# A change to a kernel

A Trainium2 kernel in raw Bass. Each change is traced through the code before it is run; then its result is given, and at the end why.

## The inputs

The reference program's inputs, by name, type and shape:

~~~text
x: float32 [6250, 96]
src: int32 [200000]
dst: int32 [200000]
edge_attr_17: float32 [200000, 17]
edge_attr_32: float32 [200000, 32]
L0_gnn_W: float32 [96, 96]
L0_gnn_b: float32 [96]
L1_gnn_mW1: float32 [128, 96]
L1_gnn_mb1: float32 [96]
L1_gnn_mW2: float32 [96, 96]
L1_gnn_mb2: float32 [96]
L1_gnn_gW1: float32 [128, 96]
L1_gnn_gb1: float32 [96]
L1_gnn_gW2: float32 [96, 1]
L1_gnn_gb2: float32 [1]
L1_gnn_uW1: float32 [192, 96]
L1_gnn_ub1: float32 [96]
L1_gnn_uW2: float32 [96, 96]
L1_gnn_ub2: float32 [96]
L1_gnn_ln_g: float32 [96]
L1_gnn_ln_b: float32 [96]
L2_gnn_W1: float32 [96, 17]
L2_gnn_b1: float32 [96]
L2_gnn_W2: float32 [96, 96]
L2_gnn_b2: float32 [96]
L2_gnn_Ws: float32 [96, 96]
L2_gnn_bs: float32 [96]
L2_gnn_Wn: float32 [96, 96]
L2_gnn_bn: float32 [96]
L3_gnn_W_in: float32 [96, 96]
L3_gnn_b_in: float32 [96]
L3_gnn_gcn_W: float32 [3, 96, 96]
L3_gnn_gcn_b: float32 [3, 96]
L3_gnn_W_out: float32 [96, 96]
L3_gnn_b_out: float32 [96]
~~~

## The kernel

This version passes the check below. Parts that the changes do not touch are left out, as marked.

~~~python
import numpy as np
import concourse.bass as bass
from concourse import mybir
from contextlib import ExitStack
F32 = mybir.dt.float32
I32 = mybir.dt.int32
BF16 = mybir.dt.bfloat16
F16 = mybir.dt.float16
ALU = mybir.AluOpType
ACT = mybir.ActivationFunctionType
AX = mybir.AxisListType
SP, PE, DVE, POOL, ACTE = (mybir.EngineType.SP, mybir.EngineType.PE, mybir.EngineType.DVE,
                           mybir.EngineType.Pool, mybir.EngineType.Activation)
P = 128
N, D, E = 6250, 96, 200000
EA, EB = 32, 17
NB = -(-N // P)
NP = NB * P
FULL = N // P
REST = N - FULL * P
SC = 16
COLS = -(-(-(-E // P)) // SC) * SC
# ... lines 23 to 26 left out
G = 4
GPI = 6
TILES = (E + NB * (P - 1)) // P
Q = -(-TILES // G)
T = Q * G
PIECES = 5
CP = 80
PIECE = E // PIECES
COPIES = 2 * PIECES + 2
assert E % PIECES == 0 and PIECE % CP == 0 and Q % GPI > 0
KB = EB + 1
assert EA * G == P
# ... lines 39 to 60 stand in the diff
TT = -(-(T2 + 64) // P) * P
KC = -(-T2 // (4 * P)) * 4
TP = KC * P
OCN = 8
OC = COLS // OCN
HEAVY = 1024
HV = SN // HEAVY
# ... lines 68 to 76 stand in the diff
EPS = 1e-5
class Signal:
    def __init__(self, ctx, nc, name):
        self.sem = ctx.enter_context(nc.semaphore(name))
# ... lines 81 to 85 left out
def turns(eng, stages, n=Q, unroll=GPI):
    def place(i, s, lag):
        q = i * unroll + (s - lag)
        if isinstance(i, int) and not 0 <= q < n:
            return None
        return q, i if s >= lag else i - 1, (s - lag) % unroll
    def turn(i):
        for s in range(unroll):
            for work, *lags in stages:
                places = [place(i, s, lag) for lag in lags]
                if len(places) > 1 and any(places):
                    work(*places)
                elif places[0]:
                    work(*places[0])
    turn(0)
    with eng.Fori(1, n // unroll) as i:
        turn(i)
    turn(n // unroll)
    turn(n // unroll + 1)
def wait_past(eng, sem, base, q):
    if isinstance(q, int) and q <= 0:
        return
    eng.wait_ge(sem, base + q)
def graph_kernel(nc, x_in, src_in, dst_in, e17, e32, w):
    out_h = w["out"]
    top = ExitStack()
    with top:
        def sem(name):
            return Signal(top, nc, name)
        def sbuf(name, shape, dt=F32, ctx=top):
            return ctx.enter_context(nc.sbuf_tensor(name, shape, dt))
# ... lines 117 to 120 left out
        tab2_h = nc.dram_tensor("node_rows_wide", (NP, 2 * D), F32, kind="Internal").ap()
        tab_v = tab_h.rearrange("(b p) d -> p b d", p=P)
        tab2_v = tab2_h.rearrange("(b p) d -> p b d", p=P)
# ... lines 124 to 130 stand in the diff
        disorder = sbuf("disorder", [1, 1], I32)
        rdeg = sbuf("rdeg", [P, NB])
        dinv = sbuf("dinv", [P, NB])
        iota = sbuf("iota", [P, P])
# ... lines 135 to 142 left out
        zeros = sbuf("zeros", [P, ZR * EA])
# ... lines 144 to 163 left out
        heavy_to = sbuf("heavy_to", [P, HV])
# ... lines 165 to 173 left out
        lane_all = sbuf("lane_all", [P, T], F32, mid)
        loaded = sem("loaded")
        made = sem("made")
# ... lines 177 to 181 left out
        tables_in = sem("tables_in")
# ... lines 183 to 246 left out
        ends_hot = sem("ends_hot")
        block_mm = sem("block_mm")
        sent = sem("sent")
        ends_out = sem("ends_out")
        ends_in = sem("ends_in")
        emptied = sem("emptied")
        nothing = sem("nothing")
        panel_kept = sem("panel_kept")
# ... lines 255 to 260 stand in the diff
        rows_split = sem("rows_split")
        pair_done = sem("pair_done")
        pair_kept = [sem(f"pair_kept{k}") for k in range(2)]
# ... lines 264 to 269 left out
        def dyn(start, n):
            return bass.ds(start, n)
        sort_ctx = ExitStack()
        with sort_ctx:
            def tmp(name, shape, dt=F32):
                return sbuf(name, shape, dt, sort_ctx)
# ... lines 276 to 288 left out
            count = tmp("count", [P, NB])
# ... lines 290 to 294 left out
            total = tmp("total", [P, NB])
            HC = SC // 2
# ... lines 297 to 304 left out
            with nc.Block("sort") as block:
                @block.sync
                def _(sp):
                    sp.wait_ge(vec.sem, 3)
                    for t, a in ((dst_i, dst_in), (src_i, src_in)):
                        lanes = a[0:(P - 1) * COLS].rearrange("(p j) -> p j", j=COLS)
# ... lines 311 to 357 left out
                def _(g):
                    g.iota(iota[:, :], [[1, P]], base=0, channel_multiplier=0,
                           allow_small_or_imprecise_dtypes=True).then_inc(made.sem, 1)
                    g.iota(pos[:, :], [[1, COLS]], base=1, channel_multiplier=COLS,
                           allow_small_or_imprecise_dtypes=True).then_inc(made.sem, 1)
# ... lines 363 to 366 left out
                    g.affine_select(out=ident[:, :], in_=ident[:, :], compare_op=ALU.not_equal, fill=1.0,
                                    base=0, pattern=[[-1, P]], channel_multiplier=1).then_inc(made.sem, 1)
                    g.affine_select(out=before[:, :], in_=before[:, :], compare_op=ALU.is_gt, fill=0.0,
                                    base=0, pattern=[[1, P]], channel_multiplier=-1).then_inc(made.sem, 1)
                MADE = 7
# ... lines 372 to 413 left out
            with nc.Block("arrange") as block:
# ... lines 415 to 455 left out
                def _(v):
                    with v.If(is_unsorted(DVE)):
# ... lines 458 to 489 left out
                        def body(i, k):
                            cols = dyn(i * SC + k * HC, HC)
# ... lines 492 to 524 left out
        ADJ_MADE = 10
        adj_ctx = ExitStack()
        with adj_ctx:
            def tmp(name, shape, dt=F32):
                return sbuf(name, shape, dt, adj_ctx)
            spare = h1[:, :, :].rearrange("p a b -> p (a b)")
# ... lines 531 to 563 stand in the diff
                part_tile = accT[32:33, 0:TP].bitcast(I32)
                part_at = stmp("part_at", [P, KC], I32)
                run_i = stmp("run_i", [P, 4, HV], I32)
# ... lines 567 to 574 left out
                row_no = stmp("row_no", [NB, 2])
                cnt = stmp("cnt", [NB, NW])
                til_i = stmp("til_i", [NB, NW], I32)
                til = stmp("til", [NB, NW])
# ... lines 579 to 592 stand in the diff
                ps_n = ctx.enter_context(nc.psum_tensor("ps_tiles", [P, 2, 512], F32))
                block = ctx.enter_context(nc.Block("keys"))
                m0, v0 = MADE, vec.n
# ... lines 596 to 602 stand in the diff
                    g.iota(row_no[:, 0:1], [[0, 1]], base=0, channel_multiplier=1,
                           allow_small_or_imprecise_dtypes=True).then_inc(made.sem, 1)
                    g.wait_ge(made.sem, m0 + 5)
                    g.affine_select(out=before2[:, :], in_=before2[:, :], compare_op=ALU.is_gt, fill=0.0,
                                    base=0, pattern=[[1, NB]], channel_multiplier=-1).then_inc(made.sem, 1)
                    g.iota(tile_no, [[1, T]], base=0, channel_multiplier=0,
                           allow_small_or_imprecise_dtypes=True).then_inc(made.sem, 1)
# ... lines 610 to 616 stand in the diff
                    for w_no in range(NW + 1):
                        g.indirect_dma_start(
                            out=starts_h, out_offset=bass.IndirectOffsetOnAxis(ap=put_at[:, w_no:w_no + 1], axis=0),
                            in_=info[:, w_no, :], in_offset=None).then_inc(starts_put.sem, 16)
# ... lines 621 to 627 left out
                def step(v, ins):
                    ins.then_inc(sorted_step.sem, 1)
                    sorted_step.n += 1
                def settle(v):
                    v.wait_ge(sorted_step.sem, sorted_step.n)
                def link(v, ins):
                    step(v, ins)
                    settle(v)
# ... lines 636 to 660 left out
                def count_chunk(v, c):
                    cols = slice(c * OC, (c + 1) * OC)
                    if c:
# ... lines 664 to 680 stand in the diff
                        v.tensor_copy(totals[:, k:k + 1], totals[:, k:k + 1]).then_inc(prefix_go.sem, 1)
                        v.wait_ge(prefixed.sem, k + 1)
                        link(v, v.tensor_copy(prefix[:, 2 * k:2 * k + 2], ps_p[0:NB, 2 * k:2 * k + 2]))
# ... lines 684 to 693 left out
                    link(v, v.tensor_scalar(first_i[:, :], first_i[:, :], LOG_P, None, ALU.logical_shift_right))
                    step(v, v.tensor_copy(til[:, :], til_i[:, :]))
                    link(v, v.tensor_copy(cnt[:, :], first_i[:, :]))
# ... lines 697 to 707 stand in the diff
                    step(v, v.tensor_tensor(til_place[:, 0:NW], til_end[:, :], til[:, :], ALU.subtract))
                    link(v, v.tensor_tensor(til_place[:, NW:NW + 1], prefix[:, 3:4], row_no[:, 0:1], ALU.add))
# ... lines 710 to 735 stand in the diff
                    link(v, v.tensor_copy(tiles_f, tiles_i))
                    for end, size, start in ((t_end, tiles_f, t_start), (e_end, total, e_start)):
                        link(v, v.tensor_tensor_scan(end, ones_b, size, 0.0, ALU.mult, ALU.add))
# ... lines 739 to 749 left out
                def take_nodes(v, half):
                    v.wait_ge(tables_in.sem, 2 + half)
# ... lines 752 to 758 left out
                def take_rows(v, half):
                    v.wait_ge(tables_in.sem, 4 + half)
# ... lines 761 to 790 left out
                def take_heavy(v, cur):
                    runs = keys[cur].rearrange("p (k e) -> p k e", k=HV)
                    first, last = runs[:, :, 0], runs[:, :, HEAVY - 1]
                    bits = keys_i[cur].rearrange("p (k e) -> p k e", k=HV)[:, :, 0]
                    real, same, other = (run_f[:, k, :] for k in range(3))
                    step(v, v.tensor_scalar(real, first, 1.0, None, ALU.is_lt))
# ... lines 797 to 803 stand in the diff
                    link(v, v.tensor_tensor(same, same, real, ALU.mult))
                    step(v, v.tensor_tensor(run_i[:, 0, :], run_i[:, 0, :], run_i[:, 1, :], ALU.bitwise_or))
                    step(v, v.tensor_tensor(run_i[:, 2, :], run_i[:, 2, :], run_i[:, 3, :], ALU.bitwise_or))
# ... lines 807 to 810 left out
                    for k in range(HV):
                        step(v, v.tensor_scalar(runs[:, k, :], runs[:, k, :], other[:, k:k + 1], same[:, k:k + 1],
                                                ALU.mult, ALU.add))
# ... lines 814 to 819 stand in the diff
                    v.wait_ge(made.sem, m0 + 1)
                    link(v, v.tensor_scalar(lane_gray[:, :], lane_no[:, :], 1, None, ALU.logical_shift_right))
# ... lines 822 to 827 left out
                    link(v, v.tensor_scalar(sign[:, :], sign_i[:, :], -2.0, 1.0, ALU.mult, ALU.add))
                    step(v, v.memset(keys[0][:, COLS:SN], 1.0))
                    key, piece = keys_i[0][:, 0:COLS], keys_i[1][:, 0:COLS]
# ... lines 831 to 844 stand in the diff
                    count_chunk(v, 0)
                    cur = 0
# ... lines 847 to 865 left out
                        if k == LOG_SN + 1:
                            describe_tiles(v)
# ... lines 868 to 882 stand in the diff
                                 zeros[:, 0:TT * 3 // P]).then_inc(starts_zero.sem, 16)
                    sp.wait_ge(ends_out.sem, 1)
                    sp.dma_start(ends_h, end_i[:, :]).then_inc(ends_in.sem, 16)
                    sp.wait_ge(ends_in.sem, 16)
                    sp.dma_start(panel_end, ends_h.rearrange("(o b) k -> o (b k)", o=1)).then_inc(ends_in.sem, 16)
                    sp.wait_ge(starts_put.sem, 16 * (NW + 1))
                    sp.dma_start(table.rearrange("p t c -> p (t c)"),
                                 starts_h[0:T2, :].rearrange("(o t) c -> o (t c)", o=1)
                                 .to_broadcast([P, 3 * T2])).then_inc(starts_in.sem, 16)
                    with sp.If(is_unsorted(SP)):
                        sp.sem_inc(copied.sem, 16 * COPIES)
                    with sp.Else():
                        for to, of, c in ((attr_a_h, e32, EA), (attr_b_h, e17, EB)):
                            for k in range(PIECES):
                                piece = slice(k * PIECE, (k + 1) * PIECE)
# ... lines 898 to 900 left out
                            sp.dma_start(to[E:PADDED, :].rearrange("(p j) c -> p (j c)", j=ZR),
                                         zeros[0:(PADDED - E) // ZR, 0:ZR * c]).then_inc(copied.sem, 16)
# ... lines 903 to 905 left out
                    at, cur = sorted_in[0]
                    sp.wait_ge(sorted_step.sem, at)
                    sp.dma_start(keys_h.rearrange("(p j) c -> p (j c)", p=P), keys[cur]).then_inc(keys_out.sem, 16)
                    sp.wait_ge(ends_in.sem, 32)
                @block.tensor
                def _(pe):
# ... lines 912 to 927 stand in the diff
                        pe.matmul(ps_p[0:NB, 2 * k + 1:2 * k + 2], ones2[:, :], totals[:, k:k + 1], start=True,
                                  stop=True).then_inc(prefixed.sem, 1)
                    for n in range(4):
# ... lines 931 to 935 left out
                        last.then_inc(tables_in.sem, 1)
                    for n, (at, cur) in enumerate(turns_at):
                        pe.wait_ge(sorted_step.sem, at)
# ... lines 939 to 952 left out
                def _(a):
                    for n, (at, cur) in enumerate(turns_at):
                        for b in range(4):
                            a.wait_ge(sort_turned.sem, 4 * n + b + 1)
                            a.activation(keys[1 - cur][:, b * 512:(b + 1) * 512], ps_t[:, b, :],
                                         ACT.Copy).then_inc(sort_kept.sem, 1)
                    by_k = part_keys.bitcast(F32).rearrange("p (t n) -> p n t", n=KC)
                    for n in range(0, KC, 4):
                        a.wait_ge(part_turned.sem, n // 4 + 1)
                        a.activation(by_k[:, n:n + 4, :], ps_t[:, n // 4 % 4, :].rearrange("p (k t) -> p k t", t=P),
                                     ACT.Copy).then_inc(part_kept.sem, 1)
# ... lines 964 to 1016 stand in the diff
                            if k in PANEL_GROUPS:
# ... lines 1018 to 1025 stand in the diff
                            a.wait_ge(block_mm.sem, ends[k])
                            a.activation(panels[:, k, 0:PANEL_COLS[k]], ps_b[:, bank:bank + PANEL_COLS[k]],
# ... lines 1028 to 1051 stand in the diff
                @block.sync
                def _(sp):
                    def send(i):
                        for k in range(NK):
                            sp.wait_ge(panel_kept.sem, i * NK + k + 1)
                            sp.sem_inc(sent.sem, 1)
                            sp.dma_start(adj_h[k * P:(k + 1) * P, dyn(i * PANEL_COLS[k], PANEL_COLS[k])],
                                         panels[:, k, 0:PANEL_COLS[k]]).then_inc(panel_out[k].sem, 16)
# ... lines 1060 to 1068 left out
        def centre_step(v, src, dst, s):
# ... lines 1070 to 1072 left out
            v.tensor_tensor(dst[:, b, :], src[:, b, :], spread(s_sum, s), ALU.subtract).then_inc(centred.sem, 1)
# ... lines 1074 to 1120 left out
        def norm_relu(table, turned_to=None, ones=(), clear=True, squares=None, centred_already=False):
            with ExitStack() as ctx:
                ps = ctx.enter_context(nc.psum_tensor(nc_name("psT"), [P, 2, 2, 4, P], F32))
# ... lines 1124 to 1183 left out
        def load_adjacency(sp, ring, used, panels=range(NK)):
# ... lines 1185 to 1191 left out
        def multiply_panels(pe, ring, nodes, width, ps, turn, need, after):
            def panel(k, blocks):
                cols = blocks * P
# ... lines 1195 to 1229 left out
        def mean_layer():
            with ExitStack() as ctx:
                nodes = ctx.enter_context(nc.sbuf_tensor("mean_rows", [P, SB, 3 * D + 1], BF16))
                heavy_rows = ctx.enter_context(nc.sbuf_tensor("mean_heavy", [P, HV, D], F32))
                ring = ctx.enter_context(nc.sbuf_tensor("adj_ring", [P, NC, CB * 4 * P], F16))
# ... lines 1235 to 1237 left out
                with nc.sbuf_tensor("mean_rest", [P, 2, GB, D], F32) as rest:
# ... lines 1239 to 1288 left out
                ps = ctx.enter_context(nc.psum_tensor("ps_mean", [P, 4, 512], F32))
# ... lines 1290 to 1321 left out
        def graph_layers():
            cur = h
            with ExitStack() as ctx:
# ... lines 1325 to 1329 left out
                ring = ctx.enter_context(nc.sbuf_tensor("adj_ring2", [P, NC, CB * 4 * P], F16))
# ... lines 1331 to 1526 left out
        def node_product(terms, width, reader):
            pitch = 256 if width > P else P
            banks = -(-GB * pitch // 512)
            with ExitStack() as ctx:
                ps = ctx.enter_context(nc.psum_tensor(nc_name("psN"), [P, 2, banks * 512 // pitch, pitch], F32))
# ... lines 1532 to 1547 left out
        def edge_pass(kind, table, width):
            first = kind == "gated"
            ctx = ExitStack()
            with ctx:
                def tmp(name, shape, dt=F32):
                    return sbuf(nc_name(name), shape, dt, ctx)
                def psum(name, shape):
                    return ctx.enter_context(nc.psum_tensor(nc_name(name), shape, F32))
# ... lines 1556 to 1595 left out
                def past(eng, sig, q):
                    wait_past(eng, sig.sem, base[sig], q)
# ... lines 1598 to 1634 left out
                def hots_and_adds(v, with_hots, with_adds):
# ... lines 1636 to 1652 left out
                    for j in range(G):
                        if with_hots:
                            lane = lane_all[:, dyn(q * G + j, 1)]
# ... lines 1656 to 1748 left out
                if kind == "filter":
# ... lines 1750 to 1774 left out
                    def _(v):
                        def times(q, turn, r):
# ... lines 1777 to 1779 left out
                            v.tensor_tensor(msg[:, r % 3, :, :], ps_w[:, r % 2, :, 0:D], rows[:, r, :, :],
                                            ALU.mult).then_inc(edge_used.sem, 1)
# ... lines 1782 to 1796 left out
                    attrT.n += Q
                    edge_mm2.n += Q
# ... lines 1799 to 1805 stand in the diff
                def _(v):
                    for s in range(GS):
# ... lines 1808 to 1829 left out
        def keep_wide(block, ps, p0):
            s0, k0 = stored.n, product_kept.n
            @block.scalar
            def _(a):
                for s in range(GS):
# ... lines 1835 to 1837 left out
                    a.activation(wide[:, s % 2, :, :], ps[:, s % 2, 0:GB, 0:2 * D],
                                 ACT.Copy).then_inc(product_kept.sem, 1)
# ... lines 1840 to 1850 left out
        with nc.psum_tensor("ps_agg", [P, 2, 512], F32) as ps_a, nc.psum_tensor("ps_hid", [P, 2, 512], F32) as ps_b, \
                nc.psum_tensor("ps_upd", [P, 2, 8, P], F32) as ps_c, \
                nc.sbuf_tensor("sq_upd", [P, NB, D], F32) as sq, nc.Block() as block:
# ... lines 1854 to 1939 left out
        with nc.sbuf_tensor("sq_l2", [P, NB, D], F32) as sq:
# ... lines 1941 to 1993 left out
~~~

## The check

Each version is built for the chip and then run in the instruction-level simulator with its race detector on. The run must end, and the outputs must be finite and agree with the reference within bounds. A version can fail by a data race, a semaphore race, a deadlock, NaN or inf, wrong values, a read of memory that it has not written, or a refusal by the build. The simulator fills memory that was never written with NaN and refuses most reads of bytes that still belong to an earlier tile.

## Change 1, to the kernel above

~~~diff
--- before.py
+++ after.py
@@ -39,22 +39,27 @@
 SN = 2048
 LOG_SN = 11
 KEYS = P * SN
-WD = 256
-ENDS = 1 + WD // P
+QW = 4
+WD = QW * P
 NW = -(-NP // WD)
-WB = 5
+WB = 4
+LOG_WD = 9
 BUCKETS = NB * NW
+LB = NB + QW - 1
 NB_BITS = 64
 BASE = 0x20000000
 GK = 16
 HALF = GK // 2
+LR = 8
+LH = LR // 2
 LOG_P = 7
 PARTS = E // P + BUCKETS
 Q2 = -(-PARTS // GK)
 T2 = Q2 * GK
 HB = 2
 HK = 4
-NK = -(-NW // 2)
+HOT = P + WD
+NK = NW
 PANELS = NB * NK
 PANEL_GROUPS = {0: 4, 4: 4, 8: NK - 8}
 BANKS = 8
@@ -68,9 +73,9 @@
 SB = NB + HV
 NC = 3
 CB = SB // NC
-PANEL_COLS = tuple(min(2 * WD, NP - 2 * k * WD) for k in range(NK))
+PANEL_COLS = tuple(min(WD, NP - k * WD) for k in range(NK))
 assert CB * NC == SB and PANEL_COLS[NK - 1] == P
-assert (NB - 1) % BANKS == 0 and TP <= 2 * SN and NK <= 13 and KEYS > E + P and NW <= 1 << WB and COLS % OCN == 0
+assert (Q2 - 1) // LH * LH * GK + LH * GK <= TP and (NB - 1) % BANKS == 0 and TP <= 2 * SN and NK <= 13 and KEYS > E + P and NW <= 1 << WB and COLS % OCN == 0
 ZR = 8
 GB = 7
 GS = NB // GB
@@ -124,7 +129,7 @@
         keys_h = nc.dram_tensor("sorted_keys", (KEYS // P, P), F32, kind="Internal").ap()
         starts_h = nc.dram_tensor("bucket_starts", (TT, 3), F32, kind="Internal").ap()
         ends_h = nc.dram_tensor("panel_ends", (NB, NK), I32, kind="Internal").ap()
-        adj_h = nc.dram_tensor("adjacency", (NK * P, SB * 2 * WD), F16, kind="Internal").ap()
+        adj_h = nc.dram_tensor("adjacency", (NK * P, SB * WD), F16, kind="Internal").ap()
         x = sbuf("x", [P, NB, D])
         h1 = sbuf("h", [P, NB, D + 1])
         h = h1[:, :, 0:D]
@@ -255,6 +260,7 @@
         panel_out = [sem(f"panel_out{k}") for k in range(NK)]
         heavy_out = sem("heavy_out")
         heavy_cells = sem("heavy_cells")
+        lanes_in = sem("lanes_in")
         heavy_in = sem("heavy_in")
         adj_in = [sem(f"adj_in{k}") for k in range(NC)]
         adj_used = sem("adj_used")
@@ -531,33 +537,35 @@
             part_bucket = tmp("part_bucket", [P, TP])
             part_col, part_panel = (lower[k:k + 1, 0:T2].bitcast(I32) for k in (0, 96))
             panel_end = accT[64:65, 0:PANELS].bitcast(I32)
-            lanes = tmp("lanes", [P, ENDS, TP], BF16)
-            iota_h = tmp("iota_h", [P, P, HK], BF16)
+            lanes = tmp("lanes", [P, 2, TP])
+            iota_h = tmp("iota_h", [P, WD], F16)
+            heavy_cell = tmp("heavy_cell", [P, NK, HV, WD], F16)
             with ExitStack() as ctx:
                 def stmp(name, shape, dt=F32):
                     return sbuf(name, shape, dt, ctx)
                 src_k, dst_k = ends_k[:, 0, :], ends_k[:, 1, :]
                 work = ends_k[:, :, :].rearrange("p a b -> p (a b)").bitcast(F32)
-                lane_space = lanes[:, :, :].rearrange("p c t -> p (c t)")
-                src_b, dst_w, dst_half = (lane_space[:, k * COLS:(k + 1) * COLS] for k in range(3))
-                numbers = lane_space[:, 3 * COLS:3 * TP].bitcast(F32)
+                lane_space = lanes[:, :, :].rearrange("p c t -> p (c t)").bitcast(BF16)
+                src_b, dst_w, dst_quarter = (lane_space[:, k * COLS:(k + 1) * COLS] for k in range(3))
+                numbers = lane_space[:, 3 * COLS:4 * TP].bitcast(F32)
                 tile_no = numbers[0:NB, 0:T]
-                block_w, of_window, of_upper, of_lower = (numbers[:, T + k * P:T + (k + 1) * P] for k in range(4))
-                assert T + 4 * P <= 3 * (TP - COLS) // 2
+                block_w, of_window, *of_quarter = (numbers[:, T + k * P:T + (k + 1) * P] for k in range(2 + QW))
+                assert T + (2 + QW) * P <= (4 * TP - 3 * COLS) // 2 and COLS % 2 == 0
                 row_f = tile_row[:, :].bitcast(F32)
                 PC = T // 4
+                QB = NW * QW
                 assert T % 4 == 0 and PC <= 512
-                by_block = [spare[:, k * (NB + 1):(k + 1) * (NB + 1)] for k in range(10)]
+                by_block = [spare[:, k * QB:(k + 1) * QB] for k in range(10)]
                 total, tiles_f, tiles, t_end, t_start, e_end, e_start, ones_b, counts, stairs = by_block
                 tiles_i = tiles.bitcast(I32)
-                squares = [spare[0:NB, (10 + k) * (NB + 1):(10 + k) * (NB + 1) + NB] for k in range(4)]
+                squares = [spare[0:NB, (10 + k) * QB:(10 + k) * QB + NB] for k in range(4)]
                 gap, gap_step, diag, diag2 = squares
                 start_col, gap_col = stairs[0:NB, 0:1], stairs[0:NB, 1:2]
                 both_keys = stmp("keys", [P, 2 * SN])
                 keys = [both_keys[:, k * SN:(k + 1) * SN] for k in range(2)]
                 keys_i = [t.bitcast(I32) for t in keys]
-                shared = stmp("shared", [P, max(3 * T2, (NB + 1 + NW) * OC // 2)])
-                onehots = shared[:, 0:(NB + 1 + NW) * OC // 2].bitcast(BF16).rearrange("p (a b) -> p a b", b=OC)
+                shared = stmp("shared", [P, max(3 * T2, (LB + NW) * OC // 2)])
+                onehots = shared[:, 0:(LB + NW) * OC // 2].bitcast(BF16).rearrange("p (a b) -> p a b", b=OC)
                 table = shared[:, 0:3 * T2].rearrange("p (t c) -> p t c", c=3)
                 part_rows = shared[:, 0:TP].rearrange("p (k e) -> p k e", e=P)
                 part_keys = both_keys[:, 0:TP].bitcast(I32)
@@ -579,14 +587,11 @@
                 first_i = stmp("first_i", [NB, NW], I32)
                 totals = stmp("totals", [NB, 2])
                 prefix = stmp("prefix", [NB, 4])
-                cnt_end = stmp("cnt_end", [NB, NW])
-                til_end = stmp("til_end", [NB, NW])
-                til_place = stmp("til_place", [NB, NW + 1])
+                cnt_end, til_end, panel_f, til_place, info = (lane_all[0:NB, k * 16:k * 16 + n]
+                                                              for k, n in enumerate((NW, NW, NW, NW + 1, 3 * NW + 3)))
+                info = info.rearrange("p (w c) -> p w c", c=3)
                 put_at = stmp("put_at", [NB, NW + 1], I32)
-                info = stmp("info", [NB, NW + 1, 3])
-                panel_i = stmp("panel_i", [NB, 2, NW], I32)
-                panel_f = stmp("panel_f", [NB, 1, NW])
-                end_i = stmp("end_i", [NB, NK], I32)
+                panel_i, end_i = (lane_all[0:NB, 112 + k * 16:112 + k * 16 + NW].bitcast(I32) for k in range(2))
                 ps_t = ctx.enter_context(nc.psum_tensor("ps_keys", [P, 4, 512], F32))
                 ps_c = ctx.enter_context(nc.psum_tensor("ps_counts", [P, 512], F32))
                 ps_p = ctx.enter_context(nc.psum_tensor("ps_prefix", [P, 512], F32))
@@ -596,7 +601,7 @@
                 @block.gpsimd
                 def _(g):
                     g.iota(lane_no[:, :], [[0, 1]], base=0, channel_multiplier=1).then_inc(made.sem, 1)
-                    g.iota(iota_h[:, :, :], [[1, P], [0, HK]], base=0, channel_multiplier=0,
+                    g.iota(iota_h[:, :], [[1, WD]], base=0, channel_multiplier=0,
                            allow_small_or_imprecise_dtypes=True).then_inc(made.sem, 1)
                     g.memset(ones2[:, :], 1.0).then_inc(made.sem, 1)
                     g.memset(before2[:, :], 1.0).then_inc(made.sem, 1)
@@ -610,7 +615,7 @@
                     g.iota(row_f, [[P, T]], base=0, channel_multiplier=0,
                            allow_small_or_imprecise_dtypes=True).then_inc(made.sem, 1)
                     g.memset(block_w[0:NB, :], float(P)).then_inc(made.sem, 1)
-                    g.iota(of_window[0:NB + 1, :], [[0, P]], base=0, channel_multiplier=1,
+                    g.iota(of_window[0:LB, :], [[0, P]], base=0, channel_multiplier=1,
                            allow_small_or_imprecise_dtypes=True).then_inc(made.sem, 1)
                     g.wait_ge(starts_zero.sem, 16)
                     g.wait_ge(starts_go.sem, 1)
@@ -664,17 +669,22 @@
                         v.wait_ge(onehot_used.sem, c)
                     for k in range(NB):
                         v.tensor_scalar(onehots[:, k, :], src_b[:, cols], float(k), None, ALU.is_equal)
-                    v.tensor_copy(onehots[:, NB, :], dst_half[:, cols])
+                    for k in range(1, QW):
+                        v.tensor_scalar(onehots[:, NB + k - 1, :], dst_quarter[:, cols], float(k), None, ALU.is_equal)
                     for k in range(NW):
-                        last = v.tensor_scalar(onehots[:, NB + 1 + k, :], dst_w[:, cols], float(k), None, ALU.is_equal)
+                        last = v.tensor_scalar(onehots[:, LB + k, :], dst_w[:, cols], float(k), None, ALU.is_equal)
                     last.then_inc(onehot_ready.sem, 1)
                 def place_buckets(v):
                     v.wait_ge(made.sem, m0 + ADJ_MADE)
                     v.sem_inc(passed_v.sem, 1)
                     v.wait_ge(onehot_used.sem, OCN)
-                    step(v, v.tensor_scalar(of_upper[0:NB + 1, :], of_window[0:NB + 1, :], float(NB), None, ALU.is_equal))
-                    link(v, v.tensor_copy(counts[0:NB + 1, 0:NW], ps_c[0:NB + 1, 0:NW]))
-                    link(v, v.tensor_scalar(of_lower[0:NB + 1, :], of_upper[0:NB + 1, :], -2.0, 1.0, ALU.mult, ALU.add))
+                    for k in range(1, QW):
+                        step(v, v.tensor_scalar(of_quarter[k][0:LB, :], of_window[0:LB, :], float(NB + k - 1), None,
+                                                ALU.is_equal))
+                    step(v, v.tensor_scalar(of_quarter[0][0:LB, :], of_window[0:LB, :], float(NB), -2.0, ALU.is_ge,
+                                            ALU.mult))
+                    link(v, v.tensor_copy(counts[0:LB, 0:NW], ps_c[0:LB, 0:NW]))
+                    link(v, v.tensor_scalar(of_quarter[0][0:LB, :], of_quarter[0][0:LB, :], 1.0, None, ALU.add))
                     v.sem_inc(tables_go.sem, 1)
                     def rank_by_block(size, end, k):
                         link(v, v.reduce_sum(totals[:, k:k + 1], size[:, :], AX.X))
@@ -697,11 +707,10 @@
                     link(v, v.tensor_tensor(til[:, :], til[:, :], cnt[:, :], ALU.subtract))
                     link(v, v.tensor_scalar(til[:, :], til[:, :], 1.0, 1.0, ALU.add, ALU.max))
                     rank_by_block(til, til_end, 1)
-                    step(v, v.tensor_copy(end_i[:, 0:NW // 2], til_end[:, 1:NW:2]))
-                    v.tensor_copy(end_i[:, NW // 2:NK], til_end[:, NW - 1:NW]).then_inc(ends_out.sem, 1)
+                    v.tensor_copy(end_i[:, :], til_end[:, :]).then_inc(ends_out.sem, 1)
                     step(v, v.memset(info[:, NW, 0:1], 1.0))
                     step(v, v.memset(info[:, NW, 1:2], float(NB << WB)))
-                    step(v, v.memset(info[:, NW, 2:3], float((PANELS + 1 << 12) + PANELS % BANKS * 2 * WD)))
+                    step(v, v.memset(info[:, NW, 2:3], float((PANELS + 1 << 12) + PANELS % BANKS * WD)))
                     link(v, v.tensor_scalar(row_no[:, 1:2], row_no[:, 0:1], float(1 << WB), None, ALU.mult))
                     step(v, v.tensor_scalar(info[:, 0:NW, 0], cnt[:, :], 1.0, None, ALU.add))
                     step(v, v.tensor_scalar(info[:, 0:NW, 1], iota[0:NB, 0:NW], row_no[:, 1:2], None, ALU.add))
@@ -710,26 +719,19 @@
                     place_panels(v)
                     v.tensor_copy(put_at[:, :], til_place[:, :]).then_inc(starts_go.sem, 1)
                 def place_panels(v):
-                    of_window, panel = panel_i[:, 0, :], panel_i[:, 1, :]
-                    link(v, v.tensor_copy(of_window, iota[0:NB, 0:NW]))
-                    link(v, v.tensor_scalar(panel, of_window, 1, None, ALU.logical_shift_right))
-                    step(v, v.tensor_scalar(of_window, of_window, 1, LOG_P + 1, ALU.bitwise_and, ALU.logical_shift_left))
-                    link(v, v.tensor_copy(til[:, :], panel))
+                    panel = panel_i[:, :]
                     link(v, v.tensor_scalar(row_no[:, 1:2], row_no[:, 0:1], float(NK), None, ALU.mult))
-                    link(v, v.tensor_scalar(til[:, :], til[:, :], row_no[:, 1:2], None, ALU.add))
+                    link(v, v.tensor_scalar(til[:, :], iota[0:NB, 0:NW], row_no[:, 1:2], None, ALU.add))
                     link(v, v.tensor_copy(panel, til[:, :]))
-                    link(v, v.tensor_scalar(panel, panel, BANKS - 1, LOG_P + 2, ALU.bitwise_and, ALU.logical_shift_left))
-                    link(v, v.tensor_tensor(panel, panel, of_window, ALU.bitwise_or))
-                    link(v, v.tensor_copy(panel_f[:, 0, :], panel))
+                    link(v, v.tensor_scalar(panel, panel, BANKS - 1, LOG_WD, ALU.bitwise_and, ALU.logical_shift_left))
+                    step(v, v.tensor_copy(panel_f[:, :], panel))
                     link(v, v.tensor_scalar(til[:, :], til[:, :], 1.0, 4096.0, ALU.add, ALU.mult))
-                    link(v, v.tensor_tensor(info[:, 0:NW, 2], til[:, :], panel_f[:, 0, :], ALU.add))
+                    link(v, v.tensor_tensor(info[:, 0:NW, 2], til[:, :], panel_f[:, :], ALU.add))
                 def list_tiles(v):
                     v.wait_ge(tables_in.sem, 1)
-                    upper, lower_half = ps_p[:, 2 * P:2 * P + NW], ps_p[:, P:P + NW]
-                    halves = total.rearrange("p (w h) -> p w h", h=2)
-                    link(v, v.memset(ones_b, 1.0))
-                    step(v, v.tensor_copy(halves[:, :, 0], lower_half))
-                    link(v, v.tensor_copy(halves[:, :, 1], upper))
+                    step(v, v.memset(ones_b, 1.0))
+                    link(v, v.tensor_copy(total.rearrange("p (w h) -> p h w", h=QW),
+                                          ps_p[:, P:P + QB].rearrange("p (h w) -> p h w", h=QW)))
                     link(v, v.tensor_scalar(tiles_f, total, float(P - 1), None, ALU.add))
                     link(v, v.tensor_copy(tiles_i, tiles_f))
                     link(v, v.tensor_scalar(tiles_i, tiles_i, LOG_P, None, ALU.logical_shift_right))
@@ -797,7 +799,7 @@
                     link(v, v.tensor_tensor(same, first, last, ALU.is_equal))
                     step(v, v.tensor_scalar(run_i[:, 0, :], bits, 13, (NB_BITS - 1) * P, ALU.logical_shift_right,
                                             ALU.bitwise_and))
-                    step(v, v.tensor_scalar(run_i[:, 1, :], bits, 8, P - 1, ALU.logical_shift_right, ALU.bitwise_and))
+                    step(v, v.tensor_scalar(run_i[:, 1, :], bits, LOG_WD, P - 1, ALU.logical_shift_right, ALU.bitwise_and))
                     step(v, v.tensor_scalar(run_i[:, 2, :], bits, 7, ((1 << WB) - 1) * WD, ALU.logical_shift_right,
                                             ALU.bitwise_and))
                     step(v, v.tensor_scalar(run_i[:, 3, :], bits, WD - 1, None, ALU.bitwise_and))
@@ -814,6 +816,13 @@
                     settle(v)
                     link(v, v.tensor_tensor(real, real, same, ALU.mult))
                     link(v, v.tensor_copy(heavy_at[:, :], real))
+                def mark_heavy(v):
+                    for k in range(NK):
+                        cols = PANEL_COLS[k]
+                        for n in range(HV):
+                            last = v.tensor_scalar(heavy_cell[:, k, n, 0:cols], iota_h[:, 0:cols], float(WD * k),
+                                                   heavy_to[:, n:n + 1], ALU.add, ALU.is_equal)
+                    last.then_inc(heavy_cells.sem, 1)
                 turns_at, sorted_in = [], []
                 @block.vector
                 def _(v):
@@ -831,14 +840,14 @@
                     link(v, v.tensor_scalar(piece, src_k, 7, None, ALU.logical_shift_right))
                     step(v, v.tensor_copy(src_b, piece))
                     link(v, v.tensor_scalar(key, piece, 20, None, ALU.logical_shift_left))
-                    link(v, v.tensor_scalar(piece, src_k, P - 1, 8, ALU.bitwise_and, ALU.logical_shift_left))
+                    link(v, v.tensor_scalar(piece, src_k, P - 1, LOG_WD, ALU.bitwise_and, ALU.logical_shift_left))
                     link(v, v.tensor_tensor(key, key, piece, ALU.bitwise_or))
-                    link(v, v.tensor_scalar(piece, dst_k, 8, None, ALU.logical_shift_right))
+                    link(v, v.tensor_scalar(piece, dst_k, LOG_WD, None, ALU.logical_shift_right))
                     step(v, v.tensor_copy(dst_w, piece))
-                    link(v, v.tensor_scalar(src_k, piece, 15, None, ALU.logical_shift_left))
+                    link(v, v.tensor_scalar(src_k, piece, LOG_P + LOG_WD, None, ALU.logical_shift_left))
                     link(v, v.tensor_tensor(key, key, src_k, ALU.bitwise_or))
-                    link(v, v.tensor_scalar(piece, dst_k, LOG_P, 1, ALU.logical_shift_right, ALU.bitwise_and))
-                    step(v, v.tensor_copy(dst_half, piece))
+                    link(v, v.tensor_scalar(piece, dst_k, LOG_P, QW - 1, ALU.logical_shift_right, ALU.bitwise_and))
+                    step(v, v.tensor_copy(dst_quarter, piece))
                     settle(v)
                     link(v, v.tensor_scalar(piece, dst_k, WD - 1, BASE, ALU.bitwise_and, ALU.bitwise_or))
                     link(v, v.tensor_tensor(key, key, piece, ALU.bitwise_or))
@@ -868,15 +877,16 @@
                     settle(v)
                     take_heavy(v, cur)
                     sorted_in.append((sorted_step.n, cur))
+                    mark_heavy(v)
                     v.wait_ge(part_kept.sem, KC // 4)
                     piece = part_rows.rearrange("p k e -> p (k e)")
                     piece_i = piece.bitcast(I32)
-                    link(v, v.tensor_scalar(piece_i, part_keys, 8, 0xFFFFF, ALU.logical_shift_right, ALU.bitwise_and))
+                    link(v, v.tensor_scalar(piece_i, part_keys, LOG_WD, (NB_BITS << WB + LOG_P) - 1, ALU.logical_shift_right,
+                                            ALU.bitwise_and))
                     step(v, v.tensor_scalar(part_keys, part_keys, WD - 1, None, ALU.bitwise_and))
                     link(v, v.tensor_copy(piece, piece_i))
                     step(v, v.tensor_tensor(lanes[:, 0, :], piece, part_bucket[:, :], ALU.add))
-                    step(v, v.tensor_copy(lanes[:, 1, :], part_keys))
-                    link(v, v.tensor_scalar(lanes[:, 2, :], part_keys, float(P), None, ALU.subtract))
+                    link(v, v.tensor_copy(lanes[:, 1, :], part_keys))
                 @block.sync
                 def _(sp):
                     sp.dma_start(starts_h.rearrange("(p j) c -> p (j c)", p=P),
@@ -912,16 +922,17 @@
                     def count(c):
                         pe.wait_ge(onehot_ready.sem, c + 1)
                         for k in range(OC):
-                            last = pe.matmul(ps_c[0:NB + 1, 0:NW], onehots[:, 0:NB + 1, k],
-                                             onehots[:, NB + 1:NB + 1 + NW, k],
+                            last = pe.matmul(ps_c[0:LB, 0:NW], onehots[:, 0:LB, k],
+                                             onehots[:, LB:LB + NW, k],
                                              start=(c == 0 and k == 0), stop=(c == OCN - 1 and k == OC - 1))
                         last.then_inc(onehot_used.sem, 1)
                     for c in range(OCN):
                         count(c)
                     pe.wait_ge(tables_go.sem, 1)
-                    pe.matmul(ps_p[:, P:P + NW], of_lower[0:NB + 1, :], counts[0:NB + 1, 0:NW], start=True, stop=True)
-                    pe.matmul(ps_p[:, 2 * P:2 * P + NW], of_upper[0:NB + 1, :], counts[0:NB + 1, 0:NW], start=True,
-                              stop=True).then_inc(tables_in.sem, 1)
+                    for k in range(QW):
+                        last = pe.matmul(ps_p[:, P + k * NW:P + (k + 1) * NW], of_quarter[k][0:LB, :],
+                                         counts[0:LB, 0:NW], start=True, stop=True)
+                    last.then_inc(tables_in.sem, 1)
                     for k in range(2):
                         pe.wait_ge(prefix_go.sem, k + 1)
                         pe.matmul(ps_p[0:NB, 2 * k:2 * k + 1], before2[:, :], totals[:, k:k + 1], start=True, stop=True)
@@ -964,53 +975,54 @@
             with ExitStack() as ctx:
                 def btmp(name, shape, dt=F32):
                     return sbuf(name, shape, dt, ctx)
-                end_hot = btmp("end_hot", [P, HB, GK // HK, ENDS, P, HK], BF16)
-                flat_hot = end_hot[:, :, :, :, :, :].rearrange("p r n c l k -> p r n (c l) k")
-                src_hot, dst_hot = flat_hot[:, :, :, 0:P, :], flat_hot[:, :, :, P:P + WD, :]
-                panels = btmp("panels", [P, NK, 2 * WD], F16)
-                target = btmp("target", [P, 2 * WD])
-                heavy_cell = btmp("heavy_cell", [P, NK, HV, 2 * WD], F16)
-                ps_b = ctx.enter_context(nc.psum_tensor("ps_blocks", [P, BANKS * 2 * WD], F32))
+                end_hot = btmp("end_hot", [P, HB, GK, HOT], F16)
+                lane_ring = btmp("lane_ring", [P, 2, LR * GK])
+                panels = spare[:, 0:NK * WD // 2].bitcast(F16).rearrange("p (k c) -> p k c", c=WD)
+                ps_b = ctx.enter_context(nc.psum_tensor("ps_blocks", [P, BANKS * WD], F32))
                 block = ctx.enter_context(nc.Block("adjacency"))
-                no_lanes = btmp("no_lanes", [P, 2 * WD], BF16)
+                no_lanes = btmp("no_lanes", [P, WD], BF16)
                 def past(eng, sig, q):
                     wait_past(eng, sig.sem, 0, q)
                 @block.vector
                 def _(v):
                     v.memset(no_lanes[:, :], 0.0).then_inc(nothing.sem, 1)
                     def hots(q, turn, r):
-                        for n in range(GK // HK):
-                            if n * HK % HALF == 0:
-                                empty = v.value_load(part_panel[:, dyn(q * GK + n * HK + HALF - 1, 1)], min_val=1,
+                        if r % LH == 0:
+                            v.wait_ge(lanes_in.sem, turn * (LR // LH) + r // LH + 1)
+                        for j in range(GK):
+                            if j % HALF == 0:
+                                empty = v.value_load(part_panel[:, dyn(q * GK + j + HALF - 1, 1)], min_val=1,
                                                      max_val=PANELS + 1)
-                                past(v, block_mm, (q - HB) * GK + n * HK + HALF)
+                                past(v, block_mm, (q - HB) * GK + j + HALF)
                                 v.sem_inc(passed_v.sem, 1)
                                 v.wait_ge(emptied.sem, empty)
-                            lane = lanes[:, :, dyn(q * GK + n * HK, HK)].unsqueeze(2)
-                            v.tensor_tensor(end_hot[:, r, n, :, :, :],
-                                            iota_h[:, :, :].unsqueeze(1).to_broadcast([P, ENDS, P, HK]),
-                                            lane.to_broadcast([P, ENDS, P, HK]), ALU.is_equal).then_inc(ends_hot.sem, 1)
-                    turns(v, [(hots, 0)], Q2, HB)
+                            at = r * GK + j
+                            v.tensor_scalar(end_hot[:, r % HB, j, 0:P], iota_h[:, 0:P], lane_ring[:, 0, at:at + 1],
+                                            None, ALU.is_equal)
+                            last = v.tensor_scalar(end_hot[:, r % HB, j, P:HOT], iota_h[:, :],
+                                                   lane_ring[:, 1, at:at + 1], None, ALU.is_equal)
+                            if j % HK == HK - 1:
+                                last.then_inc(ends_hot.sem, 1)
+                    turns(v, [(hots, 0)], Q2, LR)
                 @block.tensor
                 def _(pe):
                     pe.wait_ge(nothing.sem, 1)
                     for b in range(BANKS):
-                        pe.matmul(ps_b[:, b * 2 * WD:(b + 1) * 2 * WD], no_lanes[:, 0:P], no_lanes[:, :],
+                        pe.matmul(ps_b[:, b * WD:(b + 1) * WD], no_lanes[:, 0:P], no_lanes[:, :],
                                   start=True, stop=True).then_inc(emptied.sem, 1)
                     def count(q, turn, r):
                         at = nc.values_load_multi_w_load_instructions(
-                            part_col[:, dyn(q * GK, GK)], [PE], min_val=0, max_val=BANKS * 2 * WD - WD,
+                            part_col[:, dyn(q * GK, GK)], [PE], min_val=0, max_val=(BANKS - 1) * WD,
                             skip_runtime_bounds_check_because="a window's columns in one of the banks")[1]
                         for j in range(GK):
                             if j % HK == 0:
                                 past(pe, ends_hot, q * (GK // HK) + j // HK + 1)
-                            pe.matmul(ps_b[:, dyn(at[j], WD)], src_hot[:, r, j // HK, :, j % HK],
-                                      dst_hot[:, r, j // HK, :, j % HK],
+                            pe.matmul(ps_b[:, dyn(at[j], WD)], end_hot[:, r % HB, j, 0:P], end_hot[:, r % HB, j, P:HOT],
                                       start=False, stop=True, skip_group_check=True).then_inc(block_mm.sem, 1)
-                    turns(pe, [(count, 0)], Q2, HB)
+                    turns(pe, [(count, 0)], Q2, LR)
                 @block.scalar
                 def _(a):
-                    none = zeros[:, 0:1].to_broadcast([P, 2 * WD])
+                    none = zeros[:, 0:1].to_broadcast([P, WD])
                     def take(i, place):
                         later = place > 0 or not isinstance(i, int)
                         for k in range(NK):
@@ -1018,8 +1030,8 @@
                                 ends = nc.values_load_multi_w_load_instructions(
                                     panel_end[0:1, dyn(i * NK + k, PANEL_GROUPS[k])], [ACTE], min_val=1, max_val=T2)[1]
                                 ends = dict(zip(range(k, NK), ends))
-                            bank = (place * NK + k) % BANKS * 2 * WD
-                            old = (place * NK + k - 1) % BANKS * 2 * WD
+                            bank = (place * NK + k) % BANKS * WD
+                            old = (place * NK + k - 1) % BANKS * WD
                             if not isinstance(i, int):
                                 a.wait_ge(panel_out[k].sem, i * 16)
                                 a.sem_inc(passed_a.sem, 1)
@@ -1028,24 +1040,22 @@
                                          ACT.Copy).then_inc(panel_kept.sem, 1)
                             if k > 0 or later:
                                 a.wait_ge(panel_kept.sem, i * NK + k)
-                                a.activation(ps_b[:, old:old + 2 * WD], none, ACT.Copy).then_inc(emptied.sem, 1)
+                                a.activation(ps_b[:, old:old + WD], none, ACT.Copy).then_inc(emptied.sem, 1)
                     take(0, 0)
                     with a.Fori(0, (NB - 1) // BANKS) as n:
                         for place in range(1, BANKS + 1):
                             take(n * BANKS + place, place)
                 @block.gpsimd
                 def _(g):
-                    g.iota(target[:, :], [[1, 2 * WD]], base=0, channel_multiplier=0,
-                           allow_small_or_imprecise_dtypes=True).then_inc(made.sem, 1)
-                    g.wait_ge(made.sem, MADE + ADJ_MADE + 1)
-                    for k in range(NK):
-                        for n in range(HV):
-                            last = g.tensor_scalar(heavy_cell[:, k, n, 0:PANEL_COLS[k]], target[:, 0:PANEL_COLS[k]],
-                                                   heavy_to[:, n:n + 1], float(-2 * WD * k), ALU.subtract, ALU.is_equal)
-                        last.then_inc(heavy_cells.sem, 1)
+                    def lane_turns(q, turn, r):
+                        if r % LH == 0:
+                            past(g, ends_hot, (q - LH) * (GK // HK))
+                            g.tensor_copy(lane_ring[:, :, r * GK:(r + LH) * GK],
+                                          lanes[:, :, dyn(q * GK, LH * GK)]).then_inc(lanes_in.sem, 1)
+                    turns(g, [(lane_turns, 0)], Q2, LR)
+                    g.wait_ge(heavy_cells.sem, 1)
                     for k in range(NK):
                         cols = PANEL_COLS[k]
-                        g.wait_ge(heavy_cells.sem, k + 1)
                         g.dma_start(adj_h[k * P:(k + 1) * P, NB * cols:SB * cols].rearrange("p (n c) -> p n c", n=HV),
                                     heavy_cell[:, k, :, 0:cols]).then_inc(heavy_out.sem, 16)
                     g.wait_ge(heavy_out.sem, 16 * NK)
@@ -1799,7 +1809,7 @@
                 if kind == "gated":
                     for s in (logits, gate_ready, gate1):
                         s.n += Q
-        made.n = MADE + ADJ_MADE + 1
+        made.n = MADE + ADJ_MADE
         def vector_reader(steps):
             def reader(block, ps, p0):
                 @block.vector
~~~

### Trace

1. Hunks in order.
 - Constants: WD=512, NW=13, WB=4, LB=52, LR=8, LH=4, HOT=640, NK=NW=13.
 - `PANEL_COLS`, a new assert, `adj_h` width SB*WD, semaphore `lanes_in`.
 - `lanes` becomes F32 [P,2,TP], `iota_h` F16 [P,512]; `heavy_cell` moves to the outer context; `of_quarter` replaces upper and lower; `by_block` width is QB=52.
 - Small tiles move into `lane_all`.
 - Pool iota shapes; count and quarter one-hots; `place_buckets`; `end_i`; `place_panels`; `list_tiles`.
 - Key bit fields, `mark_heavy` on Vector, lanes as F32, PE quarter matmuls.
 - Adjacency block: `end_hot` F16, `lane_ring`, `panels` over `spare`, hots per part, Pool lane copies; `made.n` drops one.

2. Sizes. BUCKETS=637, PARTS=1562+637=2199, Q2=138, T2=2208, KC=20, TP=2560, COLS=1568, T=1612. The new assert gives 137//4*4*16+64=2240, at most 2560. `lane_space` holds 10240 BF16; three COLS take 4704, leaving 2768 floats for T+6*128=2380. Old panels were 512 columns wide, two windows of 256; new panels are one window of 512, so `PANEL_COLS` and the `adj_h` layout are unchanged (last is 6272-6144=128).

3. Key fields. Block at bit 20, window at LOG_P+LOG_WD=16 with 4 bits, lane at 9 with 7 bits, column in 9 bits: no overlap. `take_heavy` shifts 13, 9, 7, and masks with 511: block lands at 7, lane at 0, window 16 to 9, column at 0. The part mask `(NB_BITS << WB + LOG_P) - 1` is 17 bits, covering bits 9 to 25. The filler key 1.0 gives block 56, which is no listed bucket (the sentinel is 49*16). Fields agree.

4. Quarter counts. Rows 49..51 of `ps_c` count quarters 1..3. `of_quarter[k]` selects row NB+k-1; `of_quarter[0]` is `is_ge` times -2, plus 1: +1 on rows 0..48, -1 on 49..51, so quarter 0 is the remainder. The steps are settled by `link(v, v.tensor_copy(counts...` before the in-place add. PE writes columns 128..179 of one bank; the copy reads `(h w)` and stores `(w h)`, so index 4w+h is the destination block. One-hots need 65*196/2=6370 floats and `shared` has 6624.

5. `lane_all` scratch. Slots of 16: cnt_end 0, til_end 16, panel_f 32, til_place 48..61, info 64..105, panel_i 112..124, end_i 128..140; disjoint. Can a later write to `lane_all` in this block race the DMA reads of `info` and `end_i`? SP waits `starts_put` and `ends_in`, so both finish inside the block. Whether `take_nodes` or `take_rows` writes `lane_all` stands in left-out lines.

6. Panel record. til = k+13*row; `panel` is (til&7)<<9, at most 3584, equal to PE's max_val (BANKS-1)*WD. The `panel_f` step is settled by the next link before the add. The sentinel is 638<<12 plus 637%8*512, below 2^24, exact in F32. `ends_h` is [49,13] and `end_i` is [49,13].

7. `mark_heavy`. It compares iota_h+512k with `heavy_to`, the same equation as the removed Pool form. `iota_h` is covered by the wait `m0 + ADJ_MADE` in `place_buckets`. The last links of `take_heavy` settle all counted steps; the write of `heavy_to` itself is not printed. Values reach 511, exact in F16. A single increment sits on the last op, and Pool waits `heavy_cells` 1; the Trainium skill's PSUM page states the Vector queue is strict FIFO. Panel 12 writes and sends 128 columns only. Pool's removed `made` increment matches `made.n = MADE + ADJ_MADE`.

8. Lane ring. turns(Q2, LR): turn 0, loop 1..16, then q=136 and 137. Pool copies at q=0 and 4 without waiting ((4-4)*4=0). At q=8 it waits ends_hot 16, which is q=0..3 done, exactly the half overwritten. Vector at turn 0 waits 1 then 2; at q=136, 17*2+0+1=35, Pool's 35th copy. The final copy reads columns 2176..2239, all written, since the full [P,TP] is computed. No cycle: the copy for q=4 needs nothing, and the copy for q=8 needs only earlier hots.

9. `end_hot` reuse. Slot r%2 equals q%2. At j=0 Vector waits block_mm (q-2)*16+8, at j=8 (q-2)*16+16, covering the eight slots to be rewritten. For q=1, j=8 the value is 0 and is skipped rightly. `ends_hot` rises at j=3, 7, 11, 15, four per q; PE waits q*4+j//4+1. Both operands are F16, N=512 in one bank. `tensor_scalar` takes an F32 [P,1] scalar on an F16 input, a form the Trainium skill's Vector page allows.

10. Bank emptying. Does waiting for the last part of a half still terminate? `take` clears the old bank only after copying panel k, so after taking p, `emptied` is 8+p. A half starting in panel p and ending in p+7 needs p+8, hence panel p taken, whose part lies in that half: a hang. The old panels had two windows, each at least one part, so eight parts could not span eight panels. Now `ALU.max` with 1.0 allows single-part panels, so eight near-empty buckets in a row would hang.

11. Does the data reach that? A full window in one block has about 200000/49*512/6250 = 334 edges, three or four tile rows; the last window has about 69, one or two. Eight parts then span about three or four panels. At the tail the sentinel needs 638=8+630, so panel 630 taken; the last seven panels hold far more than eight parts. Only a very uneven graph meets the hang. The edge data is not printed.

12. Sentinel bank: 637%8=5, and emptied 638 means panel 629, bank 5, is cleared; ACT then works on banks 6, 7, 0..4. No PSUM conflict.

13. `panels` over `spare`: 3328 of 4753 floats, in 6656 F16 = 13*512. Keys-block uses of `spare` end with that block; `part_col` and `panel_end` come under other names (`lower`, `accT`), and `lanes` is a tensor of its own. ACT waits `panel_out[k]` before reuse. The closing waits of SP stand in left-out lines.

14. Space. Adjacency: end_hot +16384, ring +1024, panels -13312, target -2048, lanes +2048, part_bucket -2048: +2048 bytes. Keys gains heavy_cell 26624 and loses 7104 in `shared`: heavy_cell, keys and shared come to 69504, against 69632 for adjacency, with small tiles packed away. The total cannot be formed.

15. Weighing. Fields, counts, ring and banks close. Remaining risks: the hang of step 10, which needs a sparse run of buckets; hidden uses of `lane_all`; and space. The riskiest new access is the ring overwrite, closed by `past(g, ends_hot, (q - LH) * (GK // HK))`. The forecast is a pass, with deadlock the next likeliest.

Verdict before the run: it passes the check (chance of passing: 73 in 100).

### Result

The version passed the check. It also gave the right result on a Trainium2 chip.

## Why change 1 passed

A near version deadlocked:

~~~text
DeadlockException: Deadlock detected!
simulate(): machine quiescent with 6 timeline(s) still parked — deadlock:
  Core 0: PL waits for an instruction of its own.
  The program has branches, so an instruction said to be still to come may never run.
  Core 0: PL is stuck at I-10439 (Memset, kernel.py:1152): made (Sem101) is 18 and must be >= 19. PL I-10439 (Memset, kernel.py:1152) would add 1, but PL is stuck at it; 9 more instructions would add to it.
[cut]
~~~

From that version to this one:

~~~diff
--- before.py
+++ after.py
@@ -1810,5 +1810,5 @@
                     for s in (logits, gate_ready, gate1):
                         s.n += Q
-        made.n = MADE + ADJ_MADE + 1
+        made.n = MADE + ADJ_MADE
         def vector_reader(steps):
             def reader(block, ps, p0):
~~~

The easiest break is a count kept by hand. This change drops the adjacency block's Pool `g.iota(target[:, :], ...)`, whose `.then_inc(made.sem, 1)` was the one increment beyond `ADJ_MADE`. `made.n = MADE + ADJ_MADE` drops the matching 1. The base is then 7 + 10 = 17, the number of increments really given.

The near version kept `made.n = MADE + ADJ_MADE + 1`, that is 18. A wait counted from it asks for one more than can arrive. The message shows this: `made (Sem101) is 18 and must be >= 19` at Pool's I-10439 (Memset), with Pool waiting for an instruction of its own. Likely one later increment took the semaphore from 17 to 18 while the counted wait asked for 18 + 1. The later waits on `made` stand in left-out lines, so that reading rests on the message and on the single line that differs.

The rule comes from the code: a base held in Python must equal the increments issued.

The other large risk, the lane ring, is closed by `past(g, ends_hot, (q - LH) * (GK // HK))` and by the wait on `lanes_in`.

The trace in hindsight. The forecast was right. The deciding step is 7, which matched "Pool's removed `made` increment" with `made.n = MADE + ADJ_MADE`; the near version fails on exactly that line. Step 15 ranked the ring overwrite above it. Recounted, the numbers hold, but step 10 is loose in two places. Its last clause is too broad: eight one-part panels in a row hang only where one aligned half of eight parts spans eight panels. Its old panels also did not all have two windows, since with 25 windows the last panel of each block had one; its conclusion about them still holds.

Step 5's doubt over `lane_all` and step 7's over the write of `heavy_to` rest on left-out lines, as do step 13's closing waits and step 14's total; the pass settles them for the simulator, and space by the build. Step 11 guessed at the unprinted edges; the checked input did not meet the hang of step 10. The passing version still has that limit: eight one-part panels in a half would need panel p taken before its own part. Such a graph is not run.

To carry over. When a change removes an instruction that increments a semaphore, find the Python count that later waits start from and recount it against the increments that remain.
